# A change to a kernel

A Trainium2 kernel in raw Bass. Each change is traced through the code before it is run; then its result is given, and at the end why.

## The reference

~~~python
import numpy as np
import jax
import jax.numpy as jnp
def _softmax(x, axis=-1):
    return jax.nn.softmax(x, axis=axis)
def _gelu(x):
    return jax.nn.gelu(x, approximate=True)
def _silu(x):
    return jax.nn.silu(x)
def _sigmoid(x):
    return jax.nn.sigmoid(x)
def _layernorm(x, axis=-1, eps=1e-05):
    m = jnp.mean(x, axis=axis, keepdims=True)
    v = jnp.var(x, axis=axis, keepdims=True)
    return (x - m) / jnp.sqrt(v + eps)
def _scatter_add(tgt, idx, src, axis=0):
    return tgt.at[idx].add(src)
def _segment_sum(src, seg, n):
    return jax.ops.segment_sum(src, seg, n)
kernel_name = 'mk_seq_postln_d1_jaxref_r8_093476'
def setup_inputs(seed: int=0):
    np.random.seed(seed)
    _w = jnp.asarray
    def _L0_attn_setup():
        import jax, jax.numpy as jnp
        import numpy as np
        HIDDEN = 256
        HEADS = 16
        HEAD_DIM = HIDDEN // HEADS
        NEG = -10000000000.0
        key = jax.random.key(seed)
        k1, k2, k3 = jax.random.split(key, 3)
        x = jax.random.normal(k1, (2, 256, HIDDEN), dtype=jnp.float32)
        w_qkv = jax.random.normal(k2, (HIDDEN, 3 * HIDDEN), dtype=jnp.float32) / np.sqrt(HIDDEN)
        w_out = jax.random.normal(k3, (HIDDEN, HIDDEN), dtype=jnp.float32) / np.sqrt(HIDDEN)
        return {'x': x, 'w_qkv': w_qkv, 'w_out': w_out}
    _L0_attn_in = _L0_attn_setup()
    def _L0_ffn_setup():
        import jax, jax.numpy as jnp
        import numpy as np
        NUM_EXPERTS = 32
        TOP_K = 4
        HIDDEN = 256
        INTER = 96
        key = jax.random.key(seed)
        k1, k2, k3, k4 = jax.random.split(key, 4)
        hidden_states = jax.random.normal(k1, (4, 64, HIDDEN), dtype=jnp.float32)
        gate = jax.random.normal(k2, (HIDDEN, NUM_EXPERTS), dtype=jnp.float32) * 0.02
        gate_up_proj = jax.random.normal(k3, (NUM_EXPERTS, HIDDEN, 2 * INTER), dtype=jnp.float32) * 0.02
        down_proj = jax.random.normal(k4, (NUM_EXPERTS, INTER, HIDDEN), dtype=jnp.float32) * 0.02
        return {'hidden_states': hidden_states, 'gate': gate, 'gate_up_proj': gate_up_proj, 'down_proj': down_proj}
    _L0_ffn_in = _L0_ffn_setup()
    _d = {'L0_attn_x': _L0_attn_in['x'], 'L0_attn_w_qkv': _L0_attn_in['w_qkv'], 'L0_attn_w_out': _L0_attn_in['w_out'], 'L0_ffn_gate': _L0_ffn_in['gate'], 'L0_ffn_gate_up_proj': _L0_ffn_in['gate_up_proj'], 'L0_ffn_down_proj': _L0_ffn_in['down_proj']}
    _x0 = _d['L0_attn_x']
    _d['L0_attn_x'] = jax.random.normal(jax.random.fold_in(jax.random.key(seed), 1), (4, 512, 256), dtype=_x0.dtype)
    del _x0
    return _d
def reference(L0_attn_x, L0_attn_w_qkv, L0_attn_w_out, L0_ffn_gate, L0_ffn_gate_up_proj, L0_ffn_down_proj):
    def _L0_attn_ref(x, w_qkv, w_out):
        import jax, jax.numpy as jnp
        import numpy as np
        HIDDEN = 256
        HEADS = 16
        HEAD_DIM = HIDDEN // HEADS
        NEG = -10000000000.0
        b, s, _ = x.shape
        qkv = x @ w_qkv
        qkv = qkv.reshape(b, s, 3, HEADS, HEAD_DIM)
        q, k, v = (qkv[:, :, 0], qkv[:, :, 1], qkv[:, :, 2])
        scale = jnp.sqrt(jnp.float32(HEAD_DIM)).astype(x.dtype)
        q = q / scale
        scores = jnp.einsum('bqhd,bkhd->bhqk', q, k)
        causal_mask = jnp.arange(s)[:, None] >= jnp.arange(s)[None, :]
        scores = jnp.where(causal_mask[None, None], scores, NEG)
        attn = jax.nn.softmax(scores, axis=-1)
        out = jnp.einsum('bhqk,bkhd->bqhd', attn, v).reshape(b, s, HIDDEN)
        return out @ w_out
    def _L0_ffn_ref(hidden_states, gate, gate_up_proj, down_proj):
        import jax, jax.numpy as jnp
        import numpy as np
        NUM_EXPERTS = 32
        TOP_K = 4
        HIDDEN = 256
        INTER = 96
        batch_size = hidden_states.shape[0]
        x = hidden_states.reshape(-1, HIDDEN)
        num_tokens = x.shape[0]
        router_logits = jnp.einsum('TD,DE->TE', x, gate)
        routing_weights = jax.nn.softmax(router_logits.astype(jnp.float32), axis=-1)
        top_k_weights, top_k_indices = jax.lax.top_k(routing_weights, TOP_K)
        top_k_weights = top_k_weights / top_k_weights.sum(axis=-1, keepdims=True)
        top_k_weights = top_k_weights.astype(x.dtype)
        router_weights = jnp.zeros((num_tokens, NUM_EXPERTS), dtype=x.dtype)
        token_indices = jnp.broadcast_to(jnp.arange(num_tokens)[:, None], top_k_indices.shape)
        router_weights = router_weights.at[token_indices, top_k_indices].set(top_k_weights)
        gate_up = jnp.einsum('TD,EDF->TEF', x, gate_up_proj)
        g, u = jnp.split(gate_up, 2, axis=-1)
        gated = u * jax.nn.silu(g)
        next_states = jnp.einsum('TEF,EFD->TED', gated, down_proj)
        next_states = (next_states * router_weights[..., None]).sum(axis=1)
        return next_states.reshape(batch_size, -1, HIDDEN)
    x = L0_attn_x
    x = _layernorm(x + _L0_attn_ref(x, L0_attn_w_qkv, L0_attn_w_out), axis=-1)
    x = _layernorm(x + _L0_ffn_ref(x, L0_ffn_gate, L0_ffn_gate_up_proj, L0_ffn_down_proj), axis=-1)
    return x
_drawn_inputs = setup_inputs
def setup_inputs(seed=0):
    import zlib
    import numpy as np
    out = dict(_drawn_inputs(seed))
    spreads = {}
    factors = {'L0_ffn_gate': 8.0, 'L0_ffn_gate_up_proj': 8.0, 'L0_ffn_down_proj': 8.0}
    for name, (base, spread) in spreads.items():
        noise = np.random.default_rng([zlib.crc32(name.encode()), seed]).standard_normal(out[name].shape)
        drawn = base * np.exp(spread * noise) if base else spread * noise
        out[name] = jnp.asarray(drawn.astype(out[name].dtype))
    for name, factor in factors.items():
        out[name] = (out[name] * factor).astype(out[name].dtype)
    return out
~~~

## The kernel

This version passes the check below. Parts that the changes do not touch are left out, as marked.

~~~python
from contextlib import ExitStack
import concourse.bass as bass
from concourse import mybir
ALU = mybir.AluOpType
ACT = mybir.ActivationFunctionType
AX = mybir.AxisListType
F32 = mybir.dt.float32
BF16 = mybir.dt.bfloat16
I32 = mybir.dt.int32
B, S, D = 4, 512, 256
H, HD = 16, 16
NE, FF = 32, 96
NT = B * S // 128
EPS = 1e-5
RG = 3
LAG = 5
NPT = 2
TOPK = 4
TILES = B * S * TOPK // 128 + NE - 1
CAP = B * S + 128
ROW = D + 4
NXG = 14
NY = 6
NYL = 4
PADDING = 1 << 20
LN_EXP_SET = 6
class Queue:
    def __init__(self, sem):
        self.sem = sem
        self.count = 0
        self.items = []
        self.seen = {}
    def wait(self, *tickets):
        for t in tickets:
            if t is None:
                continue
            sem, value = t
            if self.seen.get(id(sem), 0) < value:
                self.seen[id(sem)] = value
                self.items.append(lambda e, sem=sem, value=value: e.wait_ge(sem, value))
    def put(self, fn, *tickets):
        self.wait(*tickets)
        self.items.append(fn)
    def do(self, fn, *tickets):
        self.wait(*tickets)
        self.count += 1
        self.items.append(lambda e: fn(e).then_inc(self.sem, 1))
        return (self.sem, self.count)
    def dma(self, fn, lane, *tickets):
        self.wait(*tickets)
        lane.count += 16
        self.items.append(lambda e: fn(e).then_inc(lane.sem, 16))
        return (lane.sem, lane.count)
    def run(self, e):
        for item in self.items:
            item(e)
class Lane:
    def __init__(self, sem):
        self.sem = sem
        self.count = 0
def build(nc, x, w_qkv, w_out, gate, gup, dwn, out):
    ctx = ExitStack()
    with ctx:
        def sb(name, shape, dt):
            return ctx.enter_context(nc.sbuf_tensor(name, shape, dt))
        def sem(name):
            return ctx.enter_context(nc.semaphore(name))
        base = (nc.sbuf_base + 63) // 64 * 64
        size = {"QS": RG * 8 * S * 2, "KS": RG * 8 * S * 2, "PT": NPT * 5 * 512 * 4}
        sb("arena", [128, (sum(size.values()) + 64) // 4], F32)
        place = [base]
        def at(name, shape, dt):
            n = 4
            if dt == BF16:
                n = 2
            for d in shape[1:]:
                n *= d
            t = nc.alloc_sbuf_tensor_at(name, shape, dt, offset=place[0])
            place[0] += (n + 63) // 64 * 64
            assert place[0] <= base + sum(size.values())
            return t
        X = sb("X", [128, NT, D], F32)
        XT = sb("XT", [128, 2, 2, S], F32)
        WQ = sb("WQ", [128, 2, 3 * D], F32)
        WO = sb("WO", [128, 2, D], F32)
        GT = sb("GT", [128, 2, NE], F32)
        GU = sb("GU", [128, 2, NE * 2 * FF], F32)
        V = sb("V", [128, NT, H, HD + 1], F32)
        PA = sb("PA", [128, 2, 3, 512], BF16)
        RE = sb("RE", [128, 2, 512], F32)
        MX = sb("MX", [128, 2, 8, 4], F32)
        NM = sb("NM", [32, 2, 2, 128], BF16)
        RC = sb("RC", [128, 2, 8], F32)
        AO = sb("AO", [128, 4, H, HD], F32)
        AT = sb("AT", [128, 2, 512], F32)
        ST = sb("ST", [128, 4, 6], F32)
        MV = sb("MV", [128, 4, 2], F32)
        RS = sb("RS", [128, 4], F32)
        RZ = sb("RZ", [128, 4], F32)
        VE = sb("VE", [128, 4], F32)
        idf = sb("idf", [128, 128], F32)
# ... lines 102 to 104 left out
        XP = sb("XP", [128, 2, TOPK, ROW], F32)
        LG = sb("LG", [128, 4, NE], F32)
        T8 = sb("T8", [128, 4, 8], F32)
        IX = sb("IX", [128, 4, 8], mybir.dt.uint32)
        IE = sb("IE", [128, 16], F32)
        OH = sb("OH", [128, 16, NE], F32)
        MB = sb("MB", [128, NT, NE], BF16)
        POS = sb("POS", [128, 4, NE], F32)
        BASE = sb("BASE", [128, 2, NE], F32)
        RF = sb("RF", [128, 16], F32)
        RI = sb("RI", [128, 2, 16], I32)
        EW = sb("EW", [128, 4, TOPK], F32)
        SW = sb("SW", [128, 4], F32)
        DS = sb("DS", [128, NT * TOPK], I32)
# ... lines 119 to 125 left out
        NC = sb("NC", [NE, 4], F32)
        NI = sb("NI", [NE, 2], I32)
        NB = sb("NB", [NE, 128], BF16)
        EN = sb("EN", [128, 2 * NE], F32)
        JK = sb("JK", [128, 2, NE], F32)
        TF = sb("TF", [128, 8], F32)
        TI = sb("TI", [128, 4], I32)
        FI = sb("FI", [1, NE], I32)
        QS = at("QS", [128, RG, 8, S], BF16)
        KS = at("KS", [128, RG, 8, S], BF16)
        PT = at("PT", [128, NPT, 5, 512], F32)
        place[0] = base
        DN = at("DN", [FF, NE * D], F32)
        XG = at("XG", [128, NXG, ROW], F32)
        XGT = at("XGT", [128, 2, 2, 128], F32)
        SG = at("SG", [128, 2, FF], F32)
        HH = at("HH", [128, 2, FF], F32)
        HT = at("HT", [FF, 2, 128], F32)
        Y = at("Y", [128, NY, D], F32)
        place[0] = base
        YL = at("YL", [128, NYL, TOPK, D], F32)
        PS = ctx.enter_context(nc.psum_tensor("PS", [128, 8, 512], F32))
        SC = nc.dram_tensor("scratch_qk", [2, 3, 256, B * S], BF16)
        XS = nc.dram_tensor("scratch_slots", [NE * CAP + 128, ROW], F32)
        YK = nc.dram_tensor("scratch_y", [B * S * TOPK, D], F32)
        pe, act, dve, pool, sp = (Queue(sem(f"s_{n}")) for n in ("pe", "act", "dve", "pool", "sp"))
        lanes = {}
        def lane(name):
            if name not in lanes:
                lanes[name] = Lane(sem(f"l_{name}"))
            return lanes[name]
        z0 = pool.do(lambda e: e.memset(idf[:, :], 1.0))
        t_idf = pool.do(lambda e: e.affine_select(out=idf[:, :], in_=idf[:, :], compare_op=ALU.is_equal, fill=0.0,
                                                  base=0, pattern=[[1, 128]], channel_multiplier=-1), z0)
# ... lines 160 to 163 left out
        act.put(lambda e: e.add_instruction(mybir.InstLoadActFuncSet(
            name=nc.get_next_instruction_name(), engine=mybir.EngineType.Activation, act_func_set_id=LN_EXP_SET,
            ins=[], outs=[])))
        t_one = dve.do(lambda e: e.memset(KS[96:98, :, :, :], 1.0))
        t_v1 = dve.do(lambda e: e.memset(V[:, :, :, HD:HD + 1], 1.0))
        xr = x.rearrange("b (t p) d -> p (b t) d", p=128)
# ... lines 170 to 174 left out
        t_wo = sp.dma(lambda e: e.dma_start(WO[:, :, :], w_out.rearrange("(c p) n -> p c n", p=128)), lane("wo"))
# ... lines 176 to 192 left out
        t_xp0 = pool.do(lambda e: e.memset(XP[:, :, :, D + 2:ROW], 0.0))
        t_base = {-1: dve.do(lambda e: e.tensor_scalar(BASE[:, 1, :], iot[:, :], float(CAP), None, ALU.mult), t_iot)}
        for c in range(2):
            t_gu = sp.dma(lambda e, c=c: e.dma_start(
                GU[:, c, :].rearrange("p (x n) -> p x n", x=NE),
                gup[:, 128 * c:128 * c + 128, :].rearrange("x p n -> p x n")), lane("gu"))
        t_fill0 = sp.dma(lambda e: e.dma_start(XS[NE * CAP:NE * CAP + 128, :], pad[:, :]), lane("fill0"), t_pad)
        misc = {"n": 0, 6: None, 7: None}
        def misc_bank():
            misc["n"] += 1
            return 6 + misc["n"] % 2
        flip = {"n": 0}
        def evac(o, i, *tickets, both=False):
            flip["n"] += 1
            if flip["n"] % 2:
                return act.do(lambda e: e.activation(o, i, ACT.Copy), *tickets)
            return dve.do(lambda e: e.tensor_copy(o, i), *tickets)
        t_xt = {}
        xt_free = {}
        def unit_xt(b, c):
            k = misc_bank()
            for q in range(4):
                t = pe.do(lambda e, q=q: e.transpose(PS[:, k, 128 * q:128 * q + 128],
                                                     X[:, 4 * b + q, 128 * c:128 * c + 128], idf[:, :]),
                          misc[k], t_idf, t_x[b])
            misc[k] = t_xt[b, c] = evac(XT[:, b % 2, c, :], PS[:, k, :], t, xt_free.get(b - 2))
        part = {"n": 0, "free": [None, None], "re": [None, None]}
        t_sc = {}
        def unit_qk(b, m):
            k = misc_bank()
            for c in range(2):
                t = pe.do(lambda e, c=c: e.matmul(PS[:, k, :], WQ[:, c, 128 * m:128 * m + 128],
                                                  XT[:, b % 2, c, :], start=(c == 0), stop=(c == 1)),
                          misc[k], t_wq, t_xt[b, c])
            r = part["n"] % 2
            part["n"] += 1
            sc = 0.25 if m < 2 else 1.0
            t1 = act.do(lambda e: e.activation(PA[:, r, 0, :], PS[:, k, :], ACT.Copy, scale=sc), t, part["free"][r])
            t2 = dve.do(lambda e: e.scalar_tensor_tensor(out=RE[:, r, :], in0=PS[:, k, :], scalar=sc,
                                                         in1=PA[:, r, 0, :], op0=ALU.mult, op1=ALU.subtract),
                        t1, part["re"][r])
            misc[k] = t2
            t3 = pool.do(lambda e: e.tensor_copy(PA[:, r, 1, :], RE[:, r, :]), t2, part["free"][r])
            t4 = pool.do(lambda e: e.tensor_tensor(PA[:, r, 2, :], RE[:, r, :], PA[:, r, 1, :], ALU.subtract), t3)
            part["re"][r] = t4
            rows = 128 * (m % 2)
            part["free"][r] = t_sc[b, m] = sp.dma(
                lambda e: e.dma_start(SC[m // 2, :, rows:rows + 128, S * b:S * b + S].rearrange("q f t -> f q t"),
                                      PA[:, r, :, :]), lane(f"sc{r}"), t1, t4)
        t_v = {}
        def unit_v(b, half):
            k = misc_bank()
            for q in range(2):
                tt = 4 * b + 2 * half + q
                for c in range(2):
                    t = pe.do(lambda e, q=q, c=c, tt=tt: e.matmul(
                        PS[:, k, 256 * q:256 * q + 256], XT[:, b % 2, c, 128 * (tt % 4):128 * (tt % 4) + 128],
                        WQ[:, c, 512:768], start=(c == 0), stop=(c == 1)), misc[k], t_wq, t_xt[b, c])
            xt_free[b] = t
            a = 4 * b + 2 * half
            misc[k] = t_v[b, half] = act.do(
                lambda e: e.activation(V[:, a:a + 2, :, 0:HD],
                                       PS[:, k, :].rearrange("p (t h d) -> p t h d", t=2, h=H), ACT.Copy), t)
        KPART = [0, 0, 0, 1, 1, 2]
        QPART = [0, 1, 2, 0, 1, 0]
# ... lines 258 to 260 left out
        def load_group(g):
            b, half = g // 2, g % 2
            r = g % RG
            w = [st_done.get(g - RG)]
            for n, (dst, parts, m) in enumerate(((QS, QPART, half), (KS, KPART, 2 + half))):
                for s in range(6):
                    src = SC[n, parts[s], 128 * half:128 * half + 128, S * b:S * b + S]
                    t = sp.dma(lambda e, dst=dst, s=s, src=src: e.dma_start(
                        dst[16 * s:16 * s + 16, r, :, :], src.rearrange("(h d) t -> d h t", d=HD)),
                        lane(f"ld{r}"), t_sc[b, m], *w)
            t_ld[g] = t
# ... lines 272 to 274 left out
        def max_unit(i, u):
# ... lines 276 to 294 left out
            M = MX[:, g % 2, :, :]
# ... lines 296 to 306 left out
        def send_max(g):
            r = g % RG
            k = misc_bank()
            t = pe.do(lambda e: e.transpose(PS[0:32, k, 0:128], MX[:, g % 2, :, :].rearrange("p h q -> p (h q)"),
                                            idf[:, :]), misc[k], mx_done[g], t_idf)
            mx_free[g % 2] = t
            t1 = dve.do(lambda e: e.tensor_scalar(NM[:, g % 2, 0, :], PS[0:32, k, 0:128], -1.0, None, ALU.mult),
                        t, nm_free[g % 2])
            t2 = dve.do(lambda e: e.scalar_tensor_tensor(
                out=NM[:, g % 2, 1, :], in0=PS[0:32, k, 0:128], scalar=-1.0, in1=NM[:, g % 2, 0, :],
                op0=ALU.mult, op1=ALU.subtract), t1)
            misc[k] = t2
            for n in range(2):
                t = sp.dma(lambda e, n=n: e.dma_start(
                    QS[96 + n:97 + n, r, :, :].rearrange("p h (q c) -> p (h q) c", c=128),
                    NM[:, g % 2, n, :]), lane(f"nm{g % 2}"), t2, st_done.get(g - RG))
            nm_free[g % 2] = t_nm[g] = t
        bank_st = [None] * 3
        nst = {"n": 0}
        pv_done = {}
        t_p = {}
        def st_unit(p, u):
# ... lines 329 to 349 left out
            t_p[p, u] = pool.do(lambda e: e.affine_select(
                out=d, in_=d, compare_op=ALU.is_ge, fill=0.0, base=0,
                pattern=[[0, 1 if u < 2 else 2], [1, 128]], channel_multiplier=-1), t)
        bank_pv = [None]
        ao_free = [None]
        ao_done = {}
        def pv_blocks(p):
            for h in range(2):
                for qt in range(4):
                    for j in range(qt + 1):
                        if j == 0:
                            u, at = h, 128 * qt
                        elif j == 1:
                            u, at = 2 + h, 128 * (qt - 1)
                        elif j == 3:
                            u, at = 2 + h, 384
                        else:
                            u, at = 4, 256 * h + 128 * (qt - 2)
                        yield h, qt, j, u, at
        def pv_unit(p, n):
            b = p // 8
            for h, qt, j, u, at in list(pv_blocks(p))[4 * n:4 * n + 4]:
                o = (4 * h + qt) * 17
                t = pe.do(lambda e, h=h, qt=qt, j=j, u=u, at=at, o=o: e.matmul(
                    PS[:, 5, o:o + 17], PT[:, p % NPT, u, at:at + 128], V[:, 4 * b + j, 2 * (p % 8) + h, :],
                    start=(j == 0), stop=(j == qt)), bank_pv[0], t_p[p, u], t_v[b, j // 2], t_v1)
            if n < 4:
                return
            pv_done[p] = t
            pv = PS[:, 5, 0:136].rearrange("p (h q n) -> p h q n", h=2, q=4)
            rc = RC[:, p % 2, :].rearrange("p (h q) -> p h q", h=2)
            t1 = dve.do(lambda e: e.reciprocal(rc, pv[:, :, :, 16]), t)
            h0 = 2 * (p % 8)
            w = ao_free[0] if p % 8 == 0 else None
            for h in range(2):
                t2 = dve.do(lambda e, h=h: e.tensor_tensor(
                    AO[:, :, h0 + h, :], pv[:, h, :, 0:16],
                    rc[:, h, :].unsqueeze(2).broadcast_to([128, 4, 16]), ALU.mult), t1, w)
            bank_pv[0] = ao_done[b] = t2
        t_at = {}
        t_x1 = {}
        at_free = {}
        def unit_at(b, c):
            k = misc_bank()
            for q in range(4):
                t = pe.do(lambda e, q=q: e.transpose(
                    PS[:, k, 128 * q:128 * q + 128], AO[:, q, 8 * c:8 * c + 8, :].rearrange("p h d -> p (h d)"),
                    idf[:, :]), misc[k], ao_done[b], t_idf)
            if c == 1:
                ao_free[0] = t
            misc[k] = t_at[b, c] = evac(AT[:, c, :], PS[:, k, :], t, at_free.get(b - 1))
        def normalise(a, *ts):
            s = a % 4
            for q in range(2):
                t = dve.do(lambda e, q=q: e.bn_stats(ST[:, s + q, :], X[:, a + q, :]), ts[q % len(ts)])
                t = dve.do(lambda e, q=q: e.bn_aggr(MV[:, s + q, :], ST[:, s + q, :]), t)
            ve, y, z = VE[:, s:s + 2], RS[:, s:s + 2], RZ[:, s:s + 2]
            t = dve.do(lambda e: e.tensor_scalar(ve, MV[:, s:s + 2, 1], EPS, None, ALU.add), t)
            t = act.do(lambda e: e.activation(y, ve, ACT.Ln), t)
            t = act.do(lambda e: e.activation(y, y, ACT.Exp, scale=-0.5), t)
            t = dve.do(lambda e: e.scalar_tensor_tensor(out=z, in0=y, scalar=-0.5, in1=ve, op0=ALU.mult,
                                                        op1=ALU.mult), t)
            t = dve.do(lambda e: e.tensor_tensor(z, z, y, ALU.mult), t)
            t = dve.do(lambda e: e.scalar_tensor_tensor(out=y, in0=z, scalar=1.5, in1=y, op0=ALU.add,
                                                        op1=ALU.mult), t)
            return [dve.do(lambda e, q=q: e.tensor_scalar(X[:, a + q, :], X[:, a + q, :], MV[:, s + q, 0:1],
                                                          RS[:, s + q:s + q + 1], ALU.subtract, ALU.mult), t)
                    for q in range(2)]
        def unit_proj(b, half):
            k = misc_bank()
            for q in range(2):
                tt = 2 * half + q
                for c in range(2):
                    t = pe.do(lambda e, q=q, c=c, tt=tt: e.matmul(
                        PS[:, k, 256 * q:256 * q + 256], AT[:, c, 128 * tt:128 * tt + 128], WO[:, c, :],
                        start=(c == 0), stop=(c == 1)), misc[k], t_wo, t_at[b, c])
            if half == 1:
                at_free[b] = t
            a = 4 * b + 2 * half
            xx = X[:, a:a + 2, :].rearrange("p t d -> p (t d)")
            t = dve.do(lambda e: e.tensor_tensor(xx, PS[:, k, :], xx, ALU.add), t)
            misc[k] = t
            t_x1[a], t_x1[a + 1] = normalise(a, t)
        t_x1t = {}
        x1t_free = {}
        lists = {"n": 0, "free": [None, None], "ri": [None, None]}
        def unit_x1t(b, c):
            k = misc_bank()
            for q in range(4):
                t = pe.do(lambda e, q=q: e.transpose(
                    PS[:, k, 128 * q:128 * q + 128], X[:, 4 * b + q, 128 * c:128 * c + 128], idf[:, :]),
                    misc[k], t_x1[4 * b + q])
            misc[k] = t_x1t[b, c] = evac(X1T[:, c, :], PS[:, k, :], t, x1t_free.get(b - 1))
        def unit_route(b):
# ... lines 444 to 463 left out
            def chosen(e):
                with nc.allow_low_precision(reason="sums of 0 and at most one 1"):
                    return e.tensor_reduce(MB[:, 4 * b:4 * b + 4, :],
                                           OH[:, :, :].rearrange("p (q k) x -> p q x k", k=TOPK), AX.X, ALU.add)
# ... lines 468 to 507 left out
            lists["ri"][b % 2] = t
        later = []
        for b in range(B):
            todo = [lambda b=b, c=c: unit_xt(b, c) for c in range(2)]
            todo += [lambda b=b, m=m: unit_qk(b, m) for m in (0, 2, 1, 3)]
            todo += [lambda b=b, v=v: unit_v(b, v) for v in range(2)]
            if b < 2:
                for f in todo:
# ... lines 516 to 520 left out
            else:
                later += todo
        n_pairs = 8 * B
        for i in range(n_pairs + LAG + 1):
            if i % 4 == 0 and 0 < i // 4 <= n_pairs // 4:
# ... lines 526 to 537 left out
            if i - LAG - 1 >= 0 and (i - LAG - 1) % 8 == 7:
                b = (i - LAG - 1) // 8
                later += [lambda b=b, c=c: unit_at(b, c) for c in range(2)]
# ... lines 541 to 545 left out
        bank = {0: bank_mx[0], 1: bank_mx[1], 2: bank_st[0], 3: bank_st[1], 4: bank_st[2], 5: bank_pv[0],
                6: misc[6], 7: misc[7]}
        last = (bank_mx[0], bank_mx[1], bank_st[0], bank_st[1], bank_st[2], bank_pv[0])
        t_end = pv_done[n_pairs - 1]
        t_st = st_done[2 * B - 1]
# ... lines 551 to 555 left out
        t_fi = dve.do(lambda e: e.tensor_copy(FI[:, :], BASE[0:1, (B - 1) % 2, :]), t_base[B - 1])
        k = misc_bank()
        for tt in range(NT):
# ... lines 559 to 561 left out
        misc[k] = t
# ... lines 563 to 568 left out
        misc[k] = t
# ... lines 570 to 580 left out
        t = dve.do(lambda e: e.tensor_scalar(TF[:, 5:6], TF[:, 0:1], float(NE - 1), float(2 * FF), ALU.min,
                                             ALU.mult), t)
        t = dve.do(lambda e: e.tensor_scalar(TF[:, 6:7], TF[:, 0:1], float(NE - 1), float(D), ALU.min, ALU.mult), t)
        t_ti = dve.do(lambda e: e.tensor_copy(TI[:, 0:3], TF[:, 4:7]), t)
# ... lines 585 to 587 left out
        def fill(x):
            def go(e):
                v = e.value_load(FI[0:1, x:x + 1], min_val=0, max_val=NE * CAP - 128)
                return e.dma_start(XS[bass.ds(v, 128), :], pad[:, :])
            q = (sp, act)[x % 2]
            t_fill[x] = q.dma(go, lane(f"fill{x % 16}"), t_fi, t_pad, t_fill.get(x - 16))
        def load_tile(j):
            def go(e):
                v = e.value_load(TI[j:j + 1, 0:1], min_val=0, max_val=NE * CAP)
                return e.dma_start(XG[:, j % NXG, :], XS[bass.ds(v, 128), :])
            t_xg[j] = sp.dma(go, lane(f"xg{j % NXG}"), t_ti, t_fill0, *t_lists,
                             *[t_fill[x] for x in range(min(j + 1, NE))], xg_free.get(j - NXG), t_end, t_st)
        sv = {}
        def stage_a(j):
            k = j % 2
            for c in range(2):
                t = pe.do(lambda e, c=c: e.transpose(PS[:, k, 128 * c:128 * c + 128],
                                                     XG[:, j % NXG, 128 * c:128 * c + 128], idf[:, :]),
                          bank[k], t_xg[j], *last)
            bank[k] = sv["xgt", j] = dve.do(lambda e: e.tensor_copy(
                XGT[:, j % 2, :, :].rearrange("p c n -> p (c n)"), PS[:, k, 0:256]), t, sv.get(("gu", j - 2)))
        def stage_b(j):
            k = 2 + j % 2
            def first(e):
                sv["r", j] = e.value_load(TI[j:j + 1, 1:2], min_val=0, max_val=(NE - 1) * 2 * FF)
                sv["s", j] = e.value_load(TI[j:j + 1, 2:3], min_val=0, max_val=(NE - 1) * D)
            pe.put(first, t_ti)
            for c in range(2):
                t = pe.do(lambda e, c=c: e.matmul(PS[:, k, 0:2 * FF], XGT[:, j % 2, c, :],
                                                  GU[:, c, bass.ds(sv["r", j], 2 * FF)], start=(c == 0),
                                                  stop=(c == 1)), bank[k], sv["xgt", j], t_gu)
            sv["gu", j] = t
            t = act.do(lambda e: e.activation(SG[:, j % 2, :], PS[:, k, 0:FF], ACT.Silu), t, sv.get(("h", j - 2)))
            bank[k] = sv["h", j] = dve.do(lambda e: e.scalar_tensor_tensor(
                out=HH[:, j % 2, :], in0=PS[:, k, FF:2 * FF], scalar=XG[:, j % NXG, D:D + 1],
                in1=SG[:, j % 2, :], op0=ALU.mult, op1=ALU.mult), t, sv.get(("hh", j - 2)))
        def stage_c(j):
            k = 4 + j % 2
            sv["hh", j] = t = pe.do(lambda e: e.transpose(PS[0:FF, k, 0:128], HH[:, j % 2, :], idf[:, :]),
                                    bank[k], sv["h", j])
            bank[k] = sv["ht", j] = act.do(lambda e: e.activation(HT[:, j % 2, :], PS[0:FF, k, 0:128], ACT.Copy),
                                           t, sv.get(("dn", j - 2)))
        def stage_d(j):
            k = 6 + j % 2
            t = pe.do(lambda e: e.matmul(PS[:, k, 0:D], HT[:, j % 2, :], DN[:, bass.ds(sv["s", j], D)],
                                         start=True, stop=True), bank[k], sv["ht", j], *t_dn)
            sv["dn", j] = t
            o, i = Y[:, j % NY, :], PS[:, k, 0:D]
            bank[k] = t = act.do(lambda e: e.activation(o, i, ACT.Copy), t, y_free.get(j - NY))
            sv["y", j] = xg_free[j] = y_free[j] = pool.dma(lambda e: e.indirect_dma_start(
                out=YK[:, :], out_offset=bass.IndirectOffsetOnAxis(
                    ap=XG[:, j % NXG, D + 1:D + 2].bitcast(I32), axis=0),
                in_=Y[:, j % NY, :], in_offset=None, bounds_check=B * S * TOPK - 1, oob_is_err=False),
                lane(f"y{j % NY}"), t)
# ... lines 642 to 647 left out
        bank[6], bank[7] = misc[6], misc[7]
        for i in range(TILES + 3):
# ... lines 650 to 662 left out
        t_y = [y_free[j] for j in range(TILES - NY, TILES)]
        yl_free = {}
        acc = {}
        outr = out.rearrange("b (t p) d -> p (b t) d", p=128)
        t_out = []
        for tt in range(NT):
            r = tt % NYL
            t = sp.dma(lambda e, tt=tt, r=r: e.dma_start(
                YL[:, r, :, :], YK[512 * tt:512 * tt + 512, :].rearrange("(p k) d -> p k d", k=TOPK)),
                lane(f"yl{r}"), *t_y, yl_free.get(tt - NYL))
            t = pool.do(lambda e, r=r: e.tensor_tensor(YL[:, r, 2, :], YL[:, r, 2, :], YL[:, r, 3, :], ALU.add), t)
            t1 = dve.do(lambda e, r=r: e.tensor_tensor(YL[:, r, 0, :], YL[:, r, 0, :], YL[:, r, 1, :], ALU.add), t)
            t1 = dve.do(lambda e, r=r, tt=tt: e.tensor_tensor(X[:, tt, :], X[:, tt, :], YL[:, r, 0, :], ALU.add),
                        t1, t_x1[tt])
            acc[tt] = yl_free[tt] = dve.do(lambda e, r=r, tt=tt: e.tensor_tensor(
                X[:, tt, :], X[:, tt, :], YL[:, r, 2, :], ALU.add), t1, t)
            if tt % 2:
                a = tt - 1
                _, t = normalise(a, acc[a], acc[a + 1])
                t_out.append(sp.dma(lambda e, a=a: e.dma_start(outr[:, a:a + 2, :], X[:, a:a + 2, :]),
                                    lane(f"out"), t))
        sp.wait(t_out[-1])
        block = ctx.enter_context(nc.Block())
        @block.sync
        def _(e):
            sp.run(e)
        @block.tensor
        def _(e):
            pe.run(e)
        @block.scalar
        def _(e):
            act.run(e)
        @block.vector
        def _(e):
            dve.run(e)
        @block.gpsimd
        def _(e):
            pool.run(e)
_INS = ['L0_attn_x', 'L0_attn_w_qkv', 'L0_attn_w_out', 'L0_ffn_gate', 'L0_ffn_gate_up_proj', 'L0_ffn_down_proj']
def kernel(**inputs):
# ... lines 703 to 708 left out
    for name in _INS:
        a = _np.ascontiguousarray(inputs[name])
        arrays[f"in_{name}_dram"] = a
        args.append(nc.dram_tensor(f"in_{name}_dram", a.shape, _mybir.dt.from_np(a.dtype), kind="ExternalInput").ap())
    args.append(nc.dram_tensor("out_0_dram", (B, S, D), F32, kind="ExternalOutput").ap())
# ... lines 714 to 717 left out
~~~

## The check

Each version is built for the chip and then run in the instruction-level simulator with its race detector on. The run must end, and the outputs must be finite and agree with the reference within bounds. A version can fail by a data race, a semaphore race, a deadlock, NaN or inf, wrong values, a read of memory that it has not written, or a refusal by the build. The simulator fills memory that was never written with NaN and refuses most reads of bytes that still belong to an earlier tile.

## Change 1, to the kernel above

~~~diff
--- before.py
+++ after.py
@@ -66,33 +66,21 @@
         def sem(name):
             return ctx.enter_context(nc.semaphore(name))
         base = (nc.sbuf_base + 63) // 64 * 64
-        size = {"QS": RG * 8 * S * 2, "KS": RG * 8 * S * 2, "PT": NPT * 5 * 512 * 4}
-        sb("arena", [128, (sum(size.values()) + 64) // 4], F32)
+        region = 159 * 1024
+        sb("region", [128, (region + 64) // 4], F32)
         place = [base]
         def at(name, shape, dt):
-            n = 4
-            if dt == BF16:
-                n = 2
+            n = 2 if dt == BF16 else 4
             for d in shape[1:]:
                 n *= d
             t = nc.alloc_sbuf_tensor_at(name, shape, dt, offset=place[0])
             place[0] += (n + 63) // 64 * 64
-            assert place[0] <= base + sum(size.values())
+            assert place[0] <= base + region, (name, place[0] - base)
             return t
         X = sb("X", [128, NT, D], F32)
-        XT = sb("XT", [128, 2, 2, S], F32)
-        WQ = sb("WQ", [128, 2, 3 * D], F32)
-        WO = sb("WO", [128, 2, D], F32)
         GT = sb("GT", [128, 2, NE], F32)
-        GU = sb("GU", [128, 2, NE * 2 * FF], F32)
-        V = sb("V", [128, NT, H, HD + 1], F32)
-        PA = sb("PA", [128, 2, 3, 512], BF16)
-        RE = sb("RE", [128, 2, 512], F32)
         MX = sb("MX", [128, 2, 8, 4], F32)
         NM = sb("NM", [32, 2, 2, 128], BF16)
-        RC = sb("RC", [128, 2, 8], F32)
-        AO = sb("AO", [128, 4, H, HD], F32)
-        AT = sb("AT", [128, 2, 512], F32)
         ST = sb("ST", [128, 4, 6], F32)
         MV = sb("MV", [128, 4, 2], F32)
         RS = sb("RS", [128, 4], F32)
@@ -131,10 +119,7 @@
         TF = sb("TF", [128, 8], F32)
         TI = sb("TI", [128, 4], I32)
         FI = sb("FI", [1, NE], I32)
-        QS = at("QS", [128, RG, 8, S], BF16)
-        KS = at("KS", [128, RG, 8, S], BF16)
-        PT = at("PT", [128, NPT, 5, 512], F32)
-        place[0] = base
+        GU = at("GU", [128, NE * 2 * 2 * FF], F32)
         DN = at("DN", [FF, NE * D], F32)
         XG = at("XG", [128, NXG, ROW], F32)
         XGT = at("XGT", [128, 2, 2, 128], F32)
@@ -142,8 +127,20 @@
         HH = at("HH", [128, 2, FF], F32)
         HT = at("HT", [FF, 2, 128], F32)
         Y = at("Y", [128, NY, D], F32)
+        place[0] = base + NE // 2 * 2 * 2 * FF * 4
+        PT = at("PT", [128, NPT, 5, 512], F32)
+        QS = at("QS", [128, RG, 8, S], BF16)
+        KS = at("KS", [128, RG, 8, S], BF16)
+        XT = at("XT", [128, 2, 2, S], F32)
+        WQ = at("WQ", [128, 2, 3 * D], F32)
+        PA = at("PA", [128, 2, 3, 512], BF16)
+        RE = at("RE", [128, 2, 512], F32)
+        V = at("V", [128, 2, 4, H // 2, 7 * HD], F32)
+        AT = at("AT", [128, 2, 2, 512], F32)
+        WO = at("WO", [128, 2, D], F32)
+        RC = at("RC", [128, 512], F32)
         place[0] = base
-        YL = at("YL", [128, NYL, TOPK, D], F32)
+        YL = at("YL", [128, NYL, 2, TOPK, D], F32)
         PS = ctx.enter_context(nc.psum_tensor("PS", [128, 8, 512], F32))
         SC = nc.dram_tensor("scratch_qk", [2, 3, 256, B * S], BF16)
         XS = nc.dram_tensor("scratch_slots", [NE * CAP + 128, ROW], F32)
@@ -165,7 +162,9 @@
             name=nc.get_next_instruction_name(), engine=mybir.EngineType.Activation, act_func_set_id=LN_EXP_SET,
             ins=[], outs=[])))
         t_one = dve.do(lambda e: e.memset(KS[96:98, :, :, :], 1.0))
-        t_v1 = dve.do(lambda e: e.memset(V[:, :, :, HD:HD + 1], 1.0))
+        z5 = dve.do(lambda e: e.memset(V[:, :, :, :, :], 0.0))
+        for o in (2, 6):
+            t_v1 = dve.do(lambda e, o=o: e.memset(V[:, :, :, :, HD * o:HD * o + HD], 1.0), z5)
         xr = x.rearrange("b (t p) d -> p (b t) d", p=128)
         t_x = []
         for b in range(B):
@@ -192,10 +191,14 @@
         t_pad = pool.do(lambda e: e.memset(pad[:, D + 1:D + 2].bitcast(I32), PADDING), z4)
         t_xp0 = pool.do(lambda e: e.memset(XP[:, :, :, D + 2:ROW], 0.0))
         t_base = {-1: dve.do(lambda e: e.tensor_scalar(BASE[:, 1, :], iot[:, :], float(CAP), None, ALU.mult), t_iot)}
-        for c in range(2):
-            t_gu = sp.dma(lambda e, c=c: e.dma_start(
-                GU[:, c, :].rearrange("p (x n) -> p x n", x=NE),
-                gup[:, 128 * c:128 * c + 128, :].rearrange("x p n -> p x n")), lane("gu"))
+        gu4 = GU[:, :].rearrange("p (x c n) -> p x c n", x=NE, c=2)
+        def load_gu(a, b, name, *tickets):
+            for c in range(2):
+                t = sp.dma(lambda e, c=c: e.dma_start(
+                    gu4[:, a:b, c, :], gup[a:b, 128 * c:128 * c + 128, :].rearrange("x p n -> p x n")),
+                    lane(name), *tickets)
+            return t
+        t_gu = [load_gu(0, NE // 2, "gu0")]
         t_fill0 = sp.dma(lambda e: e.dma_start(XS[NE * CAP:NE * CAP + 128, :], pad[:, :]), lane("fill0"), t_pad)
         misc = {"n": 0, 6: None, 7: None}
         def misc_bank():
@@ -249,10 +252,12 @@
                         PS[:, k, 256 * q:256 * q + 256], XT[:, b % 2, c, 128 * (tt % 4):128 * (tt % 4) + 128],
                         WQ[:, c, 512:768], start=(c == 0), stop=(c == 1)), misc[k], t_wq, t_xt[b, c])
             xt_free[b] = t
-            a = 4 * b + 2 * half
-            misc[k] = t_v[b, half] = act.do(
-                lambda e: e.activation(V[:, a:a + 2, :, 0:HD],
-                                       PS[:, k, :].rearrange("p (t h d) -> p t h d", t=2, h=H), ACT.Copy), t)
+            for o in range(2):
+                t1 = act.do(lambda e, o=o: e.activation(
+                    V[:, b % 2, 2 * half:2 * half + 2, :, 4 * HD * o:4 * HD * o + HD],
+                    PS[:, k, :].rearrange("p (q m x d) -> p q m x d", q=2, x=2, d=HD)[:, :, :, o, :],
+                    ACT.Copy), t, t_v1, pv_done.get(8 * (b - 1) - 1))
+            misc[k] = t_v[b, half] = t1
         KPART = [0, 0, 0, 1, 1, 2]
         QPART = [0, 1, 2, 0, 1, 0]
         t_ld = {}
@@ -351,69 +356,58 @@
                 out=d, in_=d, compare_op=ALU.is_ge, fill=0.0, base=0,
                 pattern=[[0, 1 if u < 2 else 2], [1, 128]], channel_multiplier=-1), t)
         bank_pv = [None]
-        ao_free = [None]
-        ao_done = {}
-        def pv_blocks(p):
+        rc_free = [None]
+        at_done = {}
+        at_free = {}
+        t_x1 = {}
+        PV_SPLIT = [0, 2, 4, 6, 7, 8]
+        def pv_unit(p, n):
+            b, m = p // 8, p % 8
+            todo = []
             for h in range(2):
-                for qt in range(4):
-                    for j in range(qt + 1):
-                        if j == 0:
-                            u, at = h, 128 * qt
-                        elif j == 1:
-                            u, at = 2 + h, 128 * (qt - 1)
-                        elif j == 3:
-                            u, at = 2 + h, 384
-                        else:
-                            u, at = 4, 256 * h + 128 * (qt - 2)
-                        yield h, qt, j, u, at
-        def pv_unit(p, n):
-            b = p // 8
-            for h, qt, j, u, at in list(pv_blocks(p))[4 * n:4 * n + 4]:
-                o = (4 * h + qt) * 17
-                t = pe.do(lambda e, h=h, qt=qt, j=j, u=u, at=at, o=o: e.matmul(
-                    PS[:, 5, o:o + 17], PT[:, p % NPT, u, at:at + 128], V[:, 4 * b + j, 2 * (p % 8) + h, :],
-                    start=(j == 0), stop=(j == qt)), bank_pv[0], t_p[p, u], t_v[b, j // 2], t_v1)
+                todo += [(h, 0, h, 0), (h, 1, 2 + h, 0), (h, 3, 2 + h, 384), (h, 2, 4, 256 * h)]
+            todo.sort(key=lambda x: x[2])
+            for i in range(PV_SPLIT[n], PV_SPLIT[n + 1]):
+                h, j, u, at = todo[i]
+                c = 512 - 128 * j
+                t = pe.do(lambda e, i=i, h=h, j=j, u=u, at=at, c=c: e.matmul(
+                    PS[0:64, 5, 128 * j:512], V[:, b % 2, j, m, 3 * HD * h:3 * HD * h + 4 * HD],
+                    PT[:, p % NPT, u, at:at + c], start=(i == 0), stop=True, skip_group_check=(i > 0)),
+                    bank_pv[0], t_p[p, u], t_v[b, j // 2], t_v1)
             if n < 4:
                 return
             pv_done[p] = t
-            pv = PS[:, 5, 0:136].rearrange("p (h q n) -> p h q n", h=2, q=4)
-            rc = RC[:, p % 2, :].rearrange("p (h q) -> p h q", h=2)
-            t1 = dve.do(lambda e: e.reciprocal(rc, pv[:, :, :, 16]), t)
-            h0 = 2 * (p % 8)
-            w = ao_free[0] if p % 8 == 0 else None
-            for h in range(2):
-                t2 = dve.do(lambda e, h=h: e.tensor_tensor(
-                    AO[:, :, h0 + h, :], pv[:, h, :, 0:16],
-                    rc[:, h, :].unsqueeze(2).broadcast_to([128, 4, 16]), ALU.mult), t1, w)
-            bank_pv[0] = ao_done[b] = t2
-        t_at = {}
-        t_x1 = {}
-        at_free = {}
-        def unit_at(b, c):
-            k = misc_bank()
-            for q in range(4):
-                t = pe.do(lambda e, q=q: e.transpose(
-                    PS[:, k, 128 * q:128 * q + 128], AO[:, q, 8 * c:8 * c + 8, :].rearrange("p h d -> p (h d)"),
-                    idf[:, :]), misc[k], ao_done[b], t_idf)
-            if c == 1:
-                ao_free[0] = t
-            misc[k] = t_at[b, c] = evac(AT[:, c, :], PS[:, k, :], t, at_free.get(b - 1))
-        def normalise(a, *ts):
+            q = 32 * (m % 4)
+            o = AT[:, b % 2, m // 4, :]
+            t1 = dve.do(lambda e: e.tensor_copy(o[q:q + 32, :], PS[0:32, 5, :]), t, at_free.get(b - 2))
+            t2 = dve.do(lambda e: e.tensor_copy(RC[q:q + 32, :], PS[32:64, 5, :]), t, rc_free[0])
+            bank_pv[0] = t2
+            if m % 4 == 3:
+                t = dve.do(lambda e: e.reciprocal(RC[:, :], RC[:, :]), t2)
+                at_done[b] = rc_free[0] = dve.do(lambda e: e.tensor_tensor(o, o, RC[:, :], ALU.mult), t, t1)
+        norm = {}
+        def normalise(a, t):
             s = a % 4
             for q in range(2):
-                t = dve.do(lambda e, q=q: e.bn_stats(ST[:, s + q, :], X[:, a + q, :]), ts[q % len(ts)])
-                t = dve.do(lambda e, q=q: e.bn_aggr(MV[:, s + q, :], ST[:, s + q, :]), t)
+                t1 = dve.do(lambda e, q=q: e.bn_stats(ST[:, s + q, :], X[:, a + q, :]), t)
+            for q in range(2):
+                t2 = dve.do(lambda e, q=q: e.bn_aggr(MV[:, s + q, :], ST[:, s + q, :]), t1)
+            ve, y = VE[:, s:s + 2], RS[:, s:s + 2]
+            t = dve.do(lambda e: e.tensor_scalar(ve, MV[:, s:s + 2, 1], EPS, None, ALU.add), t2)
+            t = act.do(lambda e: e.activation(y, ve, ACT.Ln), t)
+            norm[a] = act.do(lambda e: e.activation(y, y, ACT.Exp, scale=-0.5), t)
+        def normalise_end(a):
+            s = a % 4
             ve, y, z = VE[:, s:s + 2], RS[:, s:s + 2], RZ[:, s:s + 2]
-            t = dve.do(lambda e: e.tensor_scalar(ve, MV[:, s:s + 2, 1], EPS, None, ALU.add), t)
-            t = act.do(lambda e: e.activation(y, ve, ACT.Ln), t)
-            t = act.do(lambda e: e.activation(y, y, ACT.Exp, scale=-0.5), t)
             t = dve.do(lambda e: e.scalar_tensor_tensor(out=z, in0=y, scalar=-0.5, in1=ve, op0=ALU.mult,
-                                                        op1=ALU.mult), t)
+                                                        op1=ALU.mult), norm[a])
             t = dve.do(lambda e: e.tensor_tensor(z, z, y, ALU.mult), t)
             t = dve.do(lambda e: e.scalar_tensor_tensor(out=y, in0=z, scalar=1.5, in1=y, op0=ALU.add,
                                                         op1=ALU.mult), t)
-            return [dve.do(lambda e, q=q: e.tensor_scalar(X[:, a + q, :], X[:, a + q, :], MV[:, s + q, 0:1],
-                                                          RS[:, s + q:s + q + 1], ALU.subtract, ALU.mult), t)
+            t = dve.do(lambda e: e.scalar_tensor_tensor(out=z, in0=MV[:, s:s + 2, 0], scalar=-1.0, in1=y,
+                                                        op0=ALU.mult, op1=ALU.mult), t)
+            return [act.do(lambda e, q=q: e.activation(X[:, a + q, :], X[:, a + q, :], ACT.Identity,
+                                                       bias=RZ[:, s + q:s + q + 1], scale=RS[:, s + q:s + q + 1]), t)
                     for q in range(2)]
         def unit_proj(b, half):
             k = misc_bank()
@@ -421,15 +415,18 @@
                 tt = 2 * half + q
                 for c in range(2):
                     t = pe.do(lambda e, q=q, c=c, tt=tt: e.matmul(
-                        PS[:, k, 256 * q:256 * q + 256], AT[:, c, 128 * tt:128 * tt + 128], WO[:, c, :],
-                        start=(c == 0), stop=(c == 1)), misc[k], t_wo, t_at[b, c])
+                        PS[:, k, 256 * q:256 * q + 256], AT[:, b % 2, c, 128 * tt:128 * tt + 128], WO[:, c, :],
+                        start=(c == 0), stop=(c == 1)), misc[k], t_wo, at_done[b])
             if half == 1:
                 at_free[b] = t
             a = 4 * b + 2 * half
             xx = X[:, a:a + 2, :].rearrange("p t d -> p (t d)")
             t = dve.do(lambda e: e.tensor_tensor(xx, PS[:, k, :], xx, ALU.add), t)
             misc[k] = t
-            t_x1[a], t_x1[a + 1] = normalise(a, t)
+            normalise(a, t)
+            if half == 1:
+                for a in (4 * b, 4 * b + 2):
+                    t_x1[a], t_x1[a + 1] = normalise_end(a)
         t_x1t = {}
         x1t_free = {}
         lists = {"n": 0, "free": [None, None], "ri": [None, None]}
@@ -507,21 +504,24 @@
                 lists["free"][r] = t
             lists["ri"][b % 2] = t
         later = []
+        start = {}
         for b in range(B):
             todo = [lambda b=b, c=c: unit_xt(b, c) for c in range(2)]
             todo += [lambda b=b, m=m: unit_qk(b, m) for m in (0, 2, 1, 3)]
-            todo += [lambda b=b, v=v: unit_v(b, v) for v in range(2)]
-            if b < 2:
-                for f in todo:
+            vs = [lambda b=b, v=v: unit_v(b, v) for v in range(2)]
+            if b < 1:
+                for f in todo + vs:
                     f()
                     if b == 0 and len(t_sc) == 2 and 0 not in t_ld:
                         load_group(0)
                 if b == 0:
                     load_group(1)
             else:
-                later += todo
+                start[max(8 * b - 12, 0)] = todo
+                start[8 * b - 1] = vs
         n_pairs = 8 * B
         for i in range(n_pairs + LAG + 1):
+            later += start.get(i, [])
             if i % 4 == 0 and 0 < i // 4 <= n_pairs // 4:
                 send_max(i // 4 - 1)
             if i >= 4 and (i + 3) % 4 == 0 and 2 <= (i + 3) // 4 < 2 * B:
@@ -537,7 +537,6 @@
                     later.pop(0)()
             if i - LAG - 1 >= 0 and (i - LAG - 1) % 8 == 7:
                 b = (i - LAG - 1) // 8
-                later += [lambda b=b, c=c: unit_at(b, c) for c in range(2)]
                 later += [lambda b=b, v=v: unit_proj(b, v) for v in range(2)]
                 later += [lambda b=b, c=c: unit_x1t(b, c) for c in range(2)]
                 later += [lambda b=b: unit_route(b)]
@@ -553,6 +552,7 @@
             t_dn.append(sp.dma(lambda e, n=n: e.dma_start(
                 DN[:, 8 * n * D:8 * n * D + 8 * D].rearrange("p (x n) -> p x n", x=8),
                 dwn[8 * n:8 * n + 8].rearrange("x p n -> p x n")), lane(f"dn{n}"), t_end, t_st))
+        t_gu.append(load_gu(NE // 2, NE, "gu1", t_end, t_st))
         t_fi = dve.do(lambda e: e.tensor_copy(FI[:, :], BASE[0:1, (B - 1) % 2, :]), t_base[B - 1])
         k = misc_bank()
         for tt in range(NT):
@@ -578,7 +578,7 @@
         t = dve.do(lambda e: e.tensor_tensor(TF[:, 2:3], TF[:, 2:3], TF[:, 3:4], ALU.mult), t)
         t = dve.do(lambda e: e.scalar_tensor_tensor(out=TF[:, 4:5], in0=TF[:, 0:1], scalar=float(CAP),
                                                     in1=TF[:, 2:3], op0=ALU.mult, op1=ALU.add), t)
-        t = dve.do(lambda e: e.tensor_scalar(TF[:, 5:6], TF[:, 0:1], float(NE - 1), float(2 * FF), ALU.min,
+        t = dve.do(lambda e: e.tensor_scalar(TF[:, 5:6], TF[:, 0:1], float(NE - 1), float(4 * FF), ALU.min,
                                              ALU.mult), t)
         t = dve.do(lambda e: e.tensor_scalar(TF[:, 6:7], TF[:, 0:1], float(NE - 1), float(D), ALU.min, ALU.mult), t)
         t_ti = dve.do(lambda e: e.tensor_copy(TI[:, 0:3], TF[:, 4:7]), t)
@@ -606,17 +606,20 @@
                           bank[k], t_xg[j], *last)
             bank[k] = sv["xgt", j] = dve.do(lambda e: e.tensor_copy(
                 XGT[:, j % 2, :, :].rearrange("p c n -> p (c n)"), PS[:, k, 0:256]), t, sv.get(("gu", j - 2)))
+        def offsets(j):
+            def go(e):
+                sv["r", j] = e.value_load(TI[j:j + 1, 1:2], min_val=0, max_val=(NE - 1) * 4 * FF)
+                sv["s", j] = e.value_load(TI[j:j + 1, 2:3], min_val=0, max_val=(NE - 1) * D)
+            return go
         def stage_b(j):
             k = 2 + j % 2
-            def first(e):
-                sv["r", j] = e.value_load(TI[j:j + 1, 1:2], min_val=0, max_val=(NE - 1) * 2 * FF)
-                sv["s", j] = e.value_load(TI[j:j + 1, 2:3], min_val=0, max_val=(NE - 1) * D)
-            pe.put(first, t_ti)
             for c in range(2):
                 t = pe.do(lambda e, c=c: e.matmul(PS[:, k, 0:2 * FF], XGT[:, j % 2, c, :],
-                                                  GU[:, c, bass.ds(sv["r", j], 2 * FF)], start=(c == 0),
-                                                  stop=(c == 1)), bank[k], sv["xgt", j], t_gu)
+                                                  GU[:, bass.ds(sv["r", j] + 2 * FF * c, 2 * FF)], start=(c == 0),
+                                                  stop=(c == 1)), bank[k], sv["xgt", j], *t_gu)
             sv["gu", j] = t
+            if j + 1 < TILES:
+                pe.put(offsets(j + 1))
             t = act.do(lambda e: e.activation(SG[:, j % 2, :], PS[:, k, 0:FF], ACT.Silu), t, sv.get(("h", j - 2)))
             bank[k] = sv["h", j] = dve.do(lambda e: e.scalar_tensor_tensor(
                 out=HH[:, j % 2, :], in0=PS[:, k, FF:2 * FF], scalar=XG[:, j % NXG, D:D + 1],
@@ -646,6 +649,7 @@
                     if j < NXG:
                         load_tile(j)
         bank[6], bank[7] = misc[6], misc[7]
+        pe.put(offsets(0), t_ti)
         for i in range(TILES + 3):
             if i < TILES:
                 stage_a(i)
@@ -662,26 +666,28 @@
             ins=[], outs=[])))
         t_y = [y_free[j] for j in range(TILES - NY, TILES)]
         yl_free = {}
-        acc = {}
         outr = out.rearrange("b (t p) d -> p (b t) d", p=128)
-        t_out = []
-        for tt in range(NT):
-            r = tt % NYL
-            t = sp.dma(lambda e, tt=tt, r=r: e.dma_start(
-                YL[:, r, :, :], YK[512 * tt:512 * tt + 512, :].rearrange("(p k) d -> p k d", k=TOPK)),
-                lane(f"yl{r}"), *t_y, yl_free.get(tt - NYL))
-            t = pool.do(lambda e, r=r: e.tensor_tensor(YL[:, r, 2, :], YL[:, r, 2, :], YL[:, r, 3, :], ALU.add), t)
-            t1 = dve.do(lambda e, r=r: e.tensor_tensor(YL[:, r, 0, :], YL[:, r, 0, :], YL[:, r, 1, :], ALU.add), t)
-            t1 = dve.do(lambda e, r=r, tt=tt: e.tensor_tensor(X[:, tt, :], X[:, tt, :], YL[:, r, 0, :], ALU.add),
-                        t1, t_x1[tt])
-            acc[tt] = yl_free[tt] = dve.do(lambda e, r=r, tt=tt: e.tensor_tensor(
-                X[:, tt, :], X[:, tt, :], YL[:, r, 2, :], ALU.add), t1, t)
-            if tt % 2:
-                a = tt - 1
-                _, t = normalise(a, acc[a], acc[a + 1])
-                t_out.append(sp.dma(lambda e, a=a: e.dma_start(outr[:, a:a + 2, :], X[:, a:a + 2, :]),
-                                    lane(f"out"), t))
-        sp.wait(t_out[-1])
+        ykr = YK[:, :].rearrange("(t p k) d -> p t k d", p=128, k=TOPK)
+        def finish(a):
+            r = (a // 2) % NYL
+            for q in range(2):
+                t = sp.dma(lambda e, q=q: e.dma_start(YL[:, r, q, :, :], ykr[:, a + q, :, :]),
+                           lane(f"yl{r}"), *t_y, yl_free.get(a - 2 * NYL))
+            y = YL[:, r, :, :, :]
+            t0 = pool.do(lambda e: e.tensor_tensor(y[:, 1, 0:2, :], y[:, 1, 0:2, :], y[:, 1, 2:4, :], ALU.add), t)
+            t1 = dve.do(lambda e: e.tensor_tensor(y[:, 0, 0:2, :], y[:, 0, 0:2, :], y[:, 0, 2:4, :], ALU.add), t)
+            t1 = dve.do(lambda e: e.tensor_tensor(y[:, :, 0, :], y[:, :, 0, :], y[:, :, 1, :], ALU.add), t0, t1)
+            yl_free[a] = dve.do(lambda e: e.tensor_tensor(X[:, a:a + 2, :], X[:, a:a + 2, :], y[:, :, 0, :],
+                                                          ALU.add), t1, t_x1[a], t_x1[a + 1])
+            normalise(a, yl_free[a])
+        def store(a):
+            _, t = normalise_end(a)
+            return sp.dma(lambda e: e.dma_start(outr[:, a:a + 2, :], X[:, a:a + 2, :]), lane("out"), t)
+        for a in range(0, NT, 2):
+            finish(a)
+            if a:
+                store(a - 2)
+        sp.wait(store(NT - 2))
         block = ctx.enter_context(nc.Block())
         @block.sync
         def _(e):
~~~

### Trace

**Step 1. Inventory, in diff order.**
- Memory: `arena` becomes `region` (159 KiB); XT, WQ, WO, GU, V, PA, RE, RC, AT move into overlays; AO is dropped; YL gains a dimension.
- V becomes [2, 4, 8, 112] with zeros and ones, filled by three memsets.
- GU is interleaved (x c n) and loaded in halves on lanes gu0 and gu1.
- `unit_v` makes two ACT writes and has new waits.
- `pv_unit` makes eight wide matmuls into PS[0:64, 5], two copies into AT and RC, then reciprocal and multiply. `unit_at` is gone.
- `normalise` is split; its end runs Identity on ACT.
- `unit_proj` reads AT[b % 2] and waits `at_done`.
- Projection work is scheduled through `start`.
- MoE: factor 4*FF, `offsets(j + 1)` loaded one tile early.
- Tail: `finish` and `store` on tile pairs.

**Step 2. Space and overlays, bytes from base.** GU 0–49152, DN –81920, XG 14560 padded –96512, XGT –98560, SG –99328, HH –100096, HT –101120, Y –107264. The second set starts at 16·2·2·96·4 = 24576: PT –45056, QS –69632, KS –94208, XT –102400, WQ –108544, PA –114688, RE –118784, V –147456, AT –155648, WO –157696, RC –159744. The limit is 162816, so both asserts hold. Globally, arena 69696 + X 16384 + the moved or dropped buffers was 187520; now 162880 + 16384 = 179264. The total shrinks.

**Step 3. Do late writers hit live bytes?** GU's first half (0–24576) overlaps nothing in attention. The second half covers PT and a little of QS; `load_gu(NE // 2, NE, "gu1", t_end, t_st)` waits for the last PV and last score matmul. DN has the same waits. XG reaches into XT: `load_tile` carries `t_end, t_st`, and XT's last reader, `unit_v(3)`, precedes PV of batch 3 on PE, where matmuls complete in program order. XGT, SG, HH, HT and Y reach XT and WQ, and are written downstream of `*last`. AT, WO and V lie above 108544, so the last projection is not disturbed. YL (0–32768) lies inside GU, and its DMA waits `*t_y`, which follows the last expert matmul.

**Step 4. V layout.** Columns are v_even 0–16, zero –32, ones 32–48, zero, v_odd 64–80, zero, ones 96–112. Head h reads 48h : 48h+64: h=0 gives [v,0,1,0], h=1 gives [0,v,0,1]. Output partitions 0–31 hold both heads and 32–63 their sums. The `unit_v` writes land at 0 and 64, matching. All gaps are filled by `z5`, ordered by `t_v1` in the ACT waits. The memset has four free dimensions; the Trainium skill's SBUF page describes operands as a 4-D layout with the channel count separate, so it fits.

**Step 5. V reuse.** Does batch 2 overwrite V[0] while batch 0 reads it? `pv_done.get(8 * (b - 1) - 1)` is pair 7 for b=2. That pair's PV is emitted around i=13, and `start[15]` queues `unit_v(2)` later, so the lookup finds it. For b=3 it is pair 15, at 21 against 23. Closed.

**Step 6. PV matmuls.** Sorted by u: (0,j0),(1,j0),(2,j1),(2,j3),(3,j1),(3,j3),(4,j2),(4,j2). Widths are 512, 384, 128, 256. The PT offsets 0, 384 and 256h equal the old block addresses. The first has `start` over all 512 columns and 64 partitions, clearing two quadrants and overwriting; the PSUM page of the Trainium skill says later ones without the flag add. Every later target was covered by i=0. No open group shares bank 5. `skip_group_check` covers the later adds. Splits [0,2,4,6,7,8] run all eight.

**Step 7. Evacuation.** m=0: rows 0–31; m=3: rows 96–127; m=4 goes to chunk 1. Feature = 32m+16x+d matches WO's chunking. `bank_pv[0] = t2` follows t1 on DVE. The reciprocal waits t2, the multiply waits it and t1, and RC reuse waits `rc_free[0]`. AT reuse waits `at_free.get(b - 2)`; projection 0 is queued at i=13 and pair 16 evacuates near 22. The removed `unit_at` waits are replaced by `at_done[b]`, which at projection time is the m=7 ticket.

**Step 8. Work scheduling.** Keys: 0, 7, 4, 15, 12, 23; none collide. b=1 needs m=0,2 before `load_group(2)` near i=5: four units from i=0. For b=3, six projection units from i=12, then five post-attention units, then two V units must be emitted before PV near i=29. XT(3) comes after V(1) in the FIFO, so `xt_free[1]` exists. For b=2 the V units must be out by about i=21: 6+5+2 = 13 units since i=12. One pop per iteration would be too few, but the pop condition is left out; the pop sits inside a nested loop, so its rate is not settled here.
Lines of `kernel`, `max_unit`, `st_unit` and `unit_route` are partly left out and are not guessed at.

**Step 9. Correction to step 8.** Batch 3's PV begins at pair 24, near i=29 or 30, with V queued at 23, as stated; batch 2's V, queued at 15, is the one facing the backlog. The conclusion stands.

**Step 10. Normalise.** z = −mean·y, and Identity(scale·x+bias) equals (x−mean)·y. The Identity operands RS and RZ are covered by the last DVE ticket. RZ slot reuse: `normalise_end(4)` waits `norm[4]`, an ACT count after Identity(0). MV reuse waits `yl_free[4]`, a DVE count after end(0). RS in the tail: Ln(4) writes RS[0:2] after Identity(0) reads it, both on ACT; the order runs through `store(0)`: SP waits for Identity(0) before it issues `finish(4)`'s loads, DVE waits for those, and Ln(4) waits for DVE. That is a write after a read on one strict FIFO queue. The skill's VectorE page warns of read-after-write on one engine, which is the opposite direction; it does not say that this one is safe without that chain. In attention, the transposes waiting `t_x1` order it through PE.

**Step 11. MoE offsets.** TI scale is 384; the largest start is 31·384+192, plus 192 = 12288, GU's exact width. `offsets(0)` waits `t_ti`; tile j+1's are loaded in stage b of j, before any use. The matmul waits both entries of `t_gu`.

**Step 12. Tail.** Slot r=(a/2)%4 and `yl_free.get(a - 8)` name the same slot. Two DMAs share a lane, but consumers wait the full later count. The pool result t0 gates the joint add. X waits both `t_x1` tickets. The last store's count covers all eight.

**Step 13. Weighing.** No certain fault appears. The riskiest new access is the second-half GU load over PT and QS, closed by `t_end, t_st`. The residual doubt is the unseen pop rate. A pass is expected.

Verdict before the run: it passes the check (chance of passing: 82 in 100).

### Result

The version passed the check.

## Why change 1 passed

A near version gave wrong values:

~~~text
output 0 (4, 512, 256): relative error 3.407e-01 (under 2e-2 is asked for); farthest at (0, 0, 130): -2.088501214981079 for 3.106668710708618
~~~

From that version to this one:

~~~diff
--- before.py
+++ after.py
@@ -139,5 +139,5 @@
         AT = at("AT", [128, 2, 2, 512], F32)
         WO = at("WO", [128, 2, D], F32)
-        RC = at("RC", [32, 2, 512], F32)
+        RC = at("RC", [128, 512], F32)
         place[0] = base
         YL = at("YL", [128, NYL, 2, TOPK, D], F32)
@@ -357,5 +357,5 @@
                 pattern=[[0, 1 if u < 2 else 2], [1, 128]], channel_multiplier=-1), t)
         bank_pv = [None]
-        rc_free = [None, None]
+        rc_free = [None]
         at_done = {}
         at_free = {}
@@ -378,8 +378,12 @@
                 return
             pv_done[p] = t
-            t1 = dve.do(lambda e: e.reciprocal(RC[:, p % 2, :], PS[32:64, 5, :]), t, rc_free[p % 2])
             q = 32 * (m % 4)
-            bank_pv[0] = rc_free[p % 2] = at_done[b] = dve.do(lambda e: e.tensor_tensor(
-                AT[q:q + 32, b % 2, m // 4, :], PS[0:32, 5, :], RC[:, p % 2, :], ALU.mult), t1, at_free.get(b - 2))
+            o = AT[:, b % 2, m // 4, :]
+            t1 = dve.do(lambda e: e.tensor_copy(o[q:q + 32, :], PS[0:32, 5, :]), t, at_free.get(b - 2))
+            t2 = dve.do(lambda e: e.tensor_copy(RC[q:q + 32, :], PS[32:64, 5, :]), t, rc_free[0])
+            bank_pv[0] = t2
+            if m % 4 == 3:
+                t = dve.do(lambda e: e.reciprocal(RC[:, :], RC[:, :]), t2)
+                at_done[b] = rc_free[0] = dve.do(lambda e: e.tensor_tensor(o, o, RC[:, :], ALU.mult), t, t1)
         norm = {}
         def normalise(a, t):
@@ -501,10 +505,11 @@
             lists["ri"][b % 2] = t
         later = []
+        start = {}
         for b in range(B):
             todo = [lambda b=b, c=c: unit_xt(b, c) for c in range(2)]
             todo += [lambda b=b, m=m: unit_qk(b, m) for m in (0, 2, 1, 3)]
-            todo += [lambda b=b, v=v: unit_v(b, v) for v in range(2)]
-            if b < 2:
-                for f in todo:
+            vs = [lambda b=b, v=v: unit_v(b, v) for v in range(2)]
+            if b < 1:
+                for f in todo + vs:
                     f()
                     if b == 0 and len(t_sc) == 2 and 0 not in t_ld:
@@ -513,7 +518,9 @@
                     load_group(1)
             else:
-                later += todo
+                start[max(8 * b - 12, 0)] = todo
+                start[8 * b - 1] = vs
         n_pairs = 8 * B
         for i in range(n_pairs + LAG + 1):
+            later += start.get(i, [])
             if i % 4 == 0 and 0 < i // 4 <= n_pairs // 4:
                 send_max(i // 4 - 1)
~~~

The easiest place to break was the reuse of V. It now has two batch slots, so `unit_v(2)` overwrites the values and PV operands of batch 0. The guard written for it is `pv_done.get(8 * (b - 1) - 1)`, a lookup made while the instruction lists are being built. If pair 7's last `pv_unit` has not been emitted, it returns `None`, and `Queue.wait` skips it silently. That rule comes from the code.

Here `start[8 * b - 1] = vs` queues V for batches 2 and 3 at i = 15 and 23. Pairs 7 and 15 complete at about 13 and 21, so both tickets exist.

The near version ran `later += todo`, V units included, for batches 2 and 3 before the pair loop. Its `unit_v(2)` could therefore be popped long before pair 7, get no wait, and replace V[0] with batch 2's values while batch 0's PV was still to come. The message fits: finite wrong values, farthest at (0, 0, 130), a batch 0 element. That the later PV matmuls were ordered after the overwrite, which would explain why no race was reported, is likely but not shown by the message. The kernel before the change also used `later += todo`, but its V had NT token slots and was never reused.

The trace in hindsight. The forecast was right. Step 5 decided it: it saw that the guard is a lookup and set the emission at 13 and 21 against the queueing at 15 and 23. A statement in step 8 is false. Step 8: "then five post-attention units, then two V units must be emitted before PV near i=29"; the two V units behind those five are batch 2's, queued at 15 and needed near 21, while batch 3's are queued at 23 behind five further units. Step 9 put this right. The space sums recount correctly. Steps 5, 8 and 9 rested on the partly left-out emission and pop lines; the pass settles that the V units came out in time. The reuse of RS on ACT in step 10 passed the checker only; on a chip it was not run.

To carry over. When a buffer shrinks to reused slots and its guard is a `.get()` on tickets collected during emission, check that the last reader of the old contents is emitted before the new writer; a missing ticket drops the wait without an error.
